# A change to a kernel

A Trainium2 kernel in raw Bass. Each change is traced through the code before it is run; then its result is given, and at the end why.

## The inputs

From the reference program:

~~~python
kernel_name = 'mk_adj_resnorm_d4_adj_r2_8c1f83'
~~~

The reference program's inputs, by name, type and shape:

~~~text
x: float32 [8, 1024, 128]
adj: float32 [8, 1024, 1024]
L0_gnn_Wq: float32 [128, 128]
L0_gnn_bq: float32 [128]
L0_gnn_Wk: float32 [128, 128]
L0_gnn_Wv: float32 [128, 128]
L0_gnn_bv: float32 [128]
L1_gnn_W: float32 [128, 128]
L1_gnn_b: float32 [128]
L2_gnn_W: float32 [128, 128]
L2_gnn_a: float32 [4, 64]
L3_gnn_B: float32 [128, 128]
~~~

## The kernel

This version passes the check below. Parts that the changes do not touch are left out, as marked.

~~~python
from contextlib import ExitStack
import concourse.bass as bass
from concourse import mybir
F32 = mybir.dt.float32
F16 = mybir.dt.float16
BF16 = mybir.dt.bfloat16
ALU = mybir.AluOpType
ACT = mybir.ActivationFunctionType
AX_X = mybir.AxisListType.X
RMAX = bass.bass_isa.ReduceOp.max
P = 128
EPS = 1e-5
# ... lines 13 to 16 left out
STEPS = 4
LOWEST = -3.0e38
TO_EIGHTS = 1.5 * 2.0 ** 26
class Graph:
    def __init__(self, base, turn=None):
        self.base, self.turn = base, turn
        self.parity = base % 2
    def before(self, n=1):
        return Graph(self.base - n, self.turn)
    def count(self, per, k=0):
        n = self.base * per + k
        return n if self.turn is None else self.turn * (2 * per) + n
    def count_own(self, per, k):
        n = (self.base // 2) * per + k
        return n if self.turn is None else self.turn * per + n
def gnn_kernel(nc, x, adj, Wq, bq, Wk, WvT, bv, W1T, b1, W2, a2, B3, out):
    NB, N, D = x.shape
    T = N // P
    H = a2.shape[0]
    DH = D // H
    SCALE = float(D) ** -0.5
    VW = 2 * DH + 2
    HW = DH + 1
    assert D == P and T == 8 and NB % 2 == 0
    x_v = x.rearrange("b (t p) d -> b p t d", p=P)
    adj_v = adj.rearrange("b (t p) m -> b p t m", p=P)
    out_v = out.rearrange("b (t p) d -> b p t d", p=P)
# ... lines 44 to 50 stand in the diff
    soft = [("st", g) for g in range(T)]
    between_scores = s_groups[5:] + at[4:] + [None]
    first_between = s_groups[5:] + at[0:5]
    softmax = [group for pair in zip(soft, between_scores) for group in pair if group]
    first_softmax = [group for pair in zip(soft, first_between) for group in pair]
    gat = [("mask", 0), ("mask", 1)] + [("c", g) for g in range(2 * H)]
# ... lines 57 to 67 stand in the diff
    assert len(ORDER["full"]) % SLOTS == 0
    SHIFT = {"first": -len(ORDER["first"]) % SLOTS, "full": 0, "last": 0}
    OLDER = ("x2T", "wh", "sj", "mask", "c", "out3")
    ctx = ExitStack()
    with ctx:
        def sb(name, shape, dt):
            return ctx.enter_context(nc.sbuf_tensor(name, shape, dt))
        def sem(name):
            return ctx.enter_context(nc.semaphore(name))
# ... lines 77 to 80 left out
        C_OF = [cmat[:, 0, :, :], cmat[:, 1, :, :], maskb[:, :, :], cmat[:, 0, :, :]]
        C_LAST = [cmat[:, 0, :, :], cmat[:, 1, :, :], adjTs[NB % 2][:, :, :], maskb[:, :, :]]
# ... lines 83 to 85 left out
        VALS = {"full": values_in(cmat[:, 1, :, :]), "last": values_in(adjs[NB % 2][:, :, :])}
# ... lines 87 to 92 left out
        x3 = sb("x3", [P, T, D], F32)
# ... lines 94 to 96 left out
        x2T = sb("x2T", [P, N], F32)
        agg1T, agg3T = qT, x2T
        vparts = sb("vparts", [P, T, H, 3, VW], BF16)
# ... lines 100 to 104 left out
        wh = sb("wh", [P, T, D + 2 * H], F32)
        sjrow = sb("sjrow", [P, 2, N], F32)
        steps = sb("steps", [P, STEPS, N], BF16)
# ... lines 108 to 117 left out
        wq_s = sb("wq_s", [P, D], F32)
        wk_s = sb("wk_s", [P, D], F32)
        wqk = sb("wqk", [P, D], F32)
# ... lines 121 to 123 left out
        wext = sb("wext", [P, D + 2 * H], F32)
        bv_s = sb("bv_s", [P, D], F32)
        b1_s = sb("b1_s", [P, D], F32)
        bqcol = sb("bqcol", [P, 2], F32)
# ... lines 128 to 141 left out
        steepsi = sb("steepsi", [P, T, H], F32)
        minussi = sb("minussi", [P, T, H], F32)
# ... lines 144 to 149 left out
        Z = ctx.enter_context(nc.psum_tensor("Z", [P, 2, 512], F32))
        qk_in = sem("qk_in")
# ... lines 152 to 159 left out
        dve_init = sem("dve_init")
        pool_init = sem("pool_init")
        act_init = sem("act_init")
        wqk_full = sem("wqk_full")
        full = {n: sem(f"{n}_full") for n in
                ("xT", "q", "v", "at", "s", "st", "agg1", "out1", "x2T", "wh", "sj", "mask", "c", "agg3", "out3")}
        read = {n: sem(f"{n}_read") for n in full if n != "out3"}
# ... lines 167 to 177 left out
        sj_in = [sem("sj_in0"), sem("sj_in1")]
# ... lines 179 to 192 left out
        minussi_made = sem("minussi_made")
# ... lines 194 to 196 left out
        vals_made = sem("vals_made")
        high_made = sem("high_made")
# ... lines 199 to 204 stand in the diff
        last_num = sem("last_num")
        rgat_made = sem("rgat_made")
# ... lines 207 to 214 left out
            return slot_[:, :, :].rearrange("p b (a c) -> p (b a) c", a=2)
        def whole(slot_):
# ... lines 217 to 222 stand in the diff
            with engine.Fori(0, NB // 2 - 2) as turn:
                step("full", Graph(2, turn))
                step("full", Graph(3, turn))
            step("full", Graph(NB - 2))
            step("full", Graph(NB - 1))
            step("last", Graph(NB))
        @block.sync
        def _(sp):
            def load(dst, src, loaded):
                sp.dma_start(dst, src).then_inc(loaded, 16)
            def on_all_partitions(row, n):
                return row.rearrange("(a d) -> a d", a=1).broadcast_to([P, n])
            load(x0[:, :, :], x_v[0], x_in)
            load(wq_s[:, :], Wq, qk_in)
            load(wk_s[:, :], Wk, qk_in)
            load(bqcol[:, 0:1], bq.rearrange("(p a) -> p a", a=1), qk_in)
            load(wv_s[:, :], WvT, wv_in)
            load(bv_s[:, :], on_all_partitions(bv, D), bv_in)
            load(wext[:, 0:D], W2, heads_in)
            load(csum[:, 0, :, :].rearrange("p t c -> p (t c)")[:, 0:2 * D],
                 a2.rearrange("(a h) c -> a (h c)", a=1).broadcast_to([P, 2 * D]), heads_in)
# ... lines 244 to 246 left out
            def number(g):
                return g.base if g.turn is None else g.turn * 2 + g.base
            def spread_sj(o):
                sp.wait_ge(read["sj"], o.count(1, 1))
                sp.dma_start(sj_dram, sjT).then_inc(sj_kept, 16)
                sp.wait_ge(sj_kept, o.count(16, 16))
            def fetch_sj(kind, o, h):
                if h >= 2:
                    sp.wait_ge(step_made, o.count(H * T, sum(1 for tile in STEP_TILES[kind] if tile[0] < h - 1)))
                    if kind == "last":
                        sp.wait_ge(c_made, o.count(H * T, (h - 1) * T))
                sp.dma_start(sjrow[:, h % 2, :], sj_dram[h:h + 1, :].broadcast_to([P, N])).then_inc(sj_in[h % 2], 16)
            def store(g):
                for k in range(2):
                    ts = slice(4 * k, 4 * k + 4)
                    sp.wait_ge(normed[3], g.count(2, k + 1))
                    sp.dma_start(out_v[number(g)][:, ts, :], x3[:, ts, :]).then_inc(stored, 16)
            def step(kind, g):
# ... lines 265 to 276 stand in the diff
            program(sp, step)
            store(Graph(NB - 1))
            sp.wait_ge(stored, 32 * NB)
        @block.gpsimd
        def _(pool):
            def load_adj(g):
                n = g.base if g.turn is None else g.turn * 2 + g.base
# ... lines 284 to 294 stand in the diff
            pool.memset(vv[:, :, D:D + 1], 1.0).then_inc(pool_init, 1)
            pool.wait_ge(pool_init, 3)
            pool.wait_ge(bv_in, 16)
            def bias_x0(g):
                pool.wait_ge(full["xT"], g.count(1, 1))
                pool.tensor_tensor(x0[:, :, :], x0[:, :, :], bv_s[:, :].unsqueeze(1).broadcast_to([P, T, D]),
# ... lines 301 to 322 left out
            def norm_apply(layer, g, xn, k):
                ts = slice(4 * k, 4 * k + 4)
                pool.tensor_tensor(xn[:, ts, :], xn[:, ts, :], meanvar[:, layer, ts, 0:1].broadcast_to([P, 4, D]),
                                   ALU.subtract).then_inc(centred, 1)
                pool.wait_ge(centred, g.count(2, k + 1))
                pool.tensor_tensor(xn[:, ts, :], xn[:, ts, :], rstd[:, layer, ts].unsqueeze(2).broadcast_to([P, 4, D]),
                                   ALU.mult).then_inc(normed[layer], 1)
# ... lines 330 to 333 left out
            def values_of(kind, o, n):
                vals, hs = VALS[kind], PIECES[kind][n]
                if n == 0:
                    pool.wait_ge(ex_made, o.count(1, 1))
                    pool.nop(nofuse=True)
                    for m in range(2):
                        pool.tensor_copy(vals[:, :, :, m * HW + DH], ex[:, m, :, :]).then_inc(vals_made, 1)
                heads = wh[:, :, 0:D].rearrange("p t (h d) -> p t h d", h=H)
                for m in range(2):
                    at = m * HW
                    pool.tensor_tensor(vals[:, :, hs, at:at + DH], heads[:, :, hs, :],
                                       ex[:, m, :, hs].unsqueeze(3).broadcast_to([P, T, hs.stop - hs.start, DH]),
                                       ALU.mult).then_inc(vals_made, 1)
# ... lines 347 to 353 stand in the diff
                pieces = len(PIECES[kind])
# ... lines 355 to 365 stand in the diff
                    pool.wait_ge(read["c"], o.count(2 * H, 2 * h + 2))
                    if h == 0:
                        pool.wait_ge(read["mask"], o.count(2, 2))
# ... lines 369 to 372 left out
                    f = [ex[:, 2 + n, :, h].unsqueeze(2).broadcast_to([P, T, HW]) for n in range(2)]
                    pool.tensor_tensor(num[:, :, :], msum[:, :, h * HW:(h + 1) * HW], cs[:, :, HW:VW], ALU.subtract)\
# ... lines 375 to 380 left out
            def add_diagonal(g):
                pool.wait_ge(full["agg1"], g.count(2, 2))
# ... lines 383 to 386 left out
            def step(kind, g):
# ... lines 388 to 395 left out
                if kind != "first":
# ... lines 397 to 399 left out
                    if o.turn is not None or o.base < NB - 2:
                        pool.wait_ge(full["c"], o.count(2 * H, 2 * H))
                        load_adj(Graph(o.base + 2, o.turn))
                if kind != "last":
                    degree_of(g)
                if kind != "first":
                    for k in range(2):
                        pool.wait_ge(split3, o.count(10, 5 * k + 1))
                        norm_apply(2, o, x3, k)
                if kind != "last":
                    for k in range(2):
                        rstd_of(1, g, [k])
            program(pool, step)
# ... lines 413 to 422 stand in the diff
                    act.wait_ge(degrees, g.count(3))
                for t in range(T):
                    if t >= STEPS:
                        act.wait_ge(rowsums, g.count(T, t - STEPS + 1))
                    act.activation(steps[:, t % STEPS, :], adjs[g.parity][:, t, :], ACT.Copy,
                                   accum_out=rowacc[:, t:t + 1]).then_inc(rowsums, 1)
            def take(kind, g, name, k, dst, src):
                act.wait_ge(full[name], g.count(PER[name], k + 1))
                return act.activation(dst, src, ACT.Copy)
            def make_maskb(g, tiles):
                for t in tiles:
                    if t == 0:
                        act.wait_ge(full["st"], g.count(T))
                        if g.turn is not None or g.base > 1:
                            act.wait_ge(full["c"], g.before().count(2 * H, -2))
                    if t % 4 == 0:
                        act.wait_ge(adj_in[g.parity][t // 4], g.count_own(16, 16))
                    act.activation(maskb[:, t, :], adjs[g.parity][:, t, :], ACT.Copy, bias=-NEG, scale=NEG)\
                        .then_inc(maskb_made, 1)
            def take_sums(name, g, dst, halves=range(2)):
                for c in halves:
                    act.wait_ge(full[name], g.count(2, c + 1))
                    act.activation(dst[:, c * 512:(c + 1) * 512], Z[:, c, :], ACT.Copy).then_inc(read[name], 1)
            def take_group(kind, g, name, k):
                o = g.before()
                src = slot(kind, name, k)
# ... lines 449 to 454 stand in the diff
                    take(kind, g, name, k, vv[:, :, 0:D], by_tile(src)).then_inc(read[name], 1)
                elif name == "at":
                    take(kind, g, name, k, adjTs[g.parity][:, k, :], whole(src)).then_inc(read[name], 1)
                elif name == "x2T":
                    take(kind, o, name, k, x2T[:, :], whole(src)).then_inc(read[name], 1)
                elif name == "wh":
# ... lines 461 to 466 stand in the diff
                act.activation(ex[:, :, :, :], exin[:, :, :, :], ACT.Exp).then_inc(ex_made, 1)
            def step_tile(kind, o, n):
                h, t = STEP_TILES[kind][n]
# ... lines 470 to 477 stand in the diff
                act.wait_ge(full["st"], g.count(T, n + 1))
                if g.turn is not None or g.base > 0 or n >= 2:
                    act.wait_ge(probs_used, g.count(T, n - 1))
                act.activation(probs[:, n % 2, :, :], slot(kind, "st", n)[:, :, :], ACT.Exp).then_inc(read["st"], 1)
            def step(kind, g):
                o = g.before()
                for name, k in {"first": first_opening, "full": opening, "last": heads_last}[kind]:
# ... lines 485 to 488 left out
                else:
                    for n in range(T):
                        exp_tile(kind, g, n)
                        if kind == "first":
                            take_group(kind, g, *first_between[n])
                        elif n < T - 1:
# ... lines 495 to 501 left out
                    if kind == "first":
                        for k in range(5, T):
                            take_group(kind, g, "at", k)
                if kind != "first":
                    for n in range(made, len(STEP_TILES[kind])):
# ... lines 507 to 516 stand in the diff
            program(act, step)
        @block.vector
        def _(dve):
            dve.wait_ge(ident_made, 2)
            dve.tensor_copy(ident16[:, :], identf[:, :]).then_inc(dve_init, 1)
            def project_heads():
                dve.wait_ge(heads_in, 32)
                heads = wext[:, 0:D].rearrange("p (h d) -> p h d", h=H)
                for n in range(2):
                    dve.tensor_tensor(rest[:, n * D:(n + 1) * D].rearrange("p (h d) -> p h d", h=H), heads,
                                      abc[:, :, n, :], ALU.mult).then_inc(dve_init, 1)
                for n in range(2):
                    dve.wait_ge(dve_init, 2 + n)
                    dve.tensor_reduce(wext[:, D + n * H:D + (n + 1) * H],
                                      rest[:, n * D:(n + 1) * D].rearrange("p (h d) -> p h d", h=H), AX_X, ALU.add)\
                        .then_inc(dve_init, 1)
                dve.wait_ge(dve_init, 5)
# ... lines 534 to 539 left out
            def guards(kind, g, tiles):
                for n in range(tiles.start, tiles.stop + 2):
                    if n < tiles.stop:
                        row_maximum(kind, g, n)
                    if tiles.start < n <= tiles.stop:
                        t = n - 1
                        dve.wait_ge(read["s"], g.count(T, t + 1))
# ... lines 547 to 553 left out
            def row_maximum(kind, g, t):
# ... lines 555 to 558 left out
                dve.tensor_tensor_reduce(out=s, in0=s, in1=maskb[:, t, :], scale=1.0, scalar=LOWEST,
                                         op0=ALU.add, op1=ALU.max, accum_out=smax[:, t:t + 1]).then_inc(read["s"], 1)
            def guard_heads(o):
                si = wh[:, :, D:D + H]
                sj = wh[:, :, D + H:D + 2 * H]
                m = mall[:, :].unsqueeze(1).broadcast_to([P, T, H])
                dve.wait_ge(read["wh"], o.count(2, 2))
                dve.tensor_reduce(mloc[:, :], si.rearrange("p t h -> p h t"), AX_X, ALU.max).then_inc(mloc_made, 1)
                dve.tensor_scalar(steepsi[:, :, :], si, STEEP, None, ALU.mult)
                dve.tensor_scalar(minussi[:, :, :], si, -1.0, None, ALU.mult).then_inc(minussi_made, 1)
                dve.wait_ge(mall_made, o.count(1, 1))
                dve.tensor_tensor(exin[:, 0, :, :], si, m, ALU.subtract).then_inc(exin_made, 1)
                dve.tensor_tensor(wsj[:, :, :], sj, m, ALU.add).then_inc(exin_made, 1)
# ... lines 572 to 578 left out
            def take_part(kind, o, n, part):
                hs = PIECES[kind][n]
# ... lines 581 to 587 stand in the diff
                c_of = (C_OF if kind == "full" else C_LAST)[h]
                if kind == "full":
                    if h == 1:
                        dve.wait_ge(low_made, o.count(NP, NP))
                    elif h == 2 and (o.turn is not None or o.base < NB - 1):
                        dve.wait_ge(full["st"], o.count(T, 2 * T))
                    elif h == 3:
                        dve.wait_ge(full["c"], o.count(2 * H, 2))
                for t in tiles:
                    if (h, t) in STEP_TILES[kind]:
                        n = STEP_TILES[kind].index((h, t))
                        dve.wait_ge(step_made, o.count(H * T, n + 1))
# ... lines 600 to 607 stand in the diff
            def context(g, k):
                zq = quarters(Z)
                dve.wait_ge(probs_used, g.count(T, 4 * k + 4))
                dve.reciprocal(rden[:, 4 * k:4 * k + 4], zq[:, :, D]).then_inc(rden_made, 1)
                dve.wait_ge(rden_made, g.count(2, k + 1))
                if k == 0:
                    dve.wait_ge(x0_biased, g.count(1, 1))
                for j in range(4):
                    t = 4 * k + j
                    ins = dve.scalar_tensor_tensor(x1[:, t, :], zq[:, j, 0:D], rden[:, t:t + 1], x0[:, t, :],
                                                   ALU.mult, ALU.add)
                ins.then_inc(y_made[0], 1)
            def norm_stats(layer, g, xn, k):
                dve.wait_ge(y_made[layer], g.count(2, k + 1))
                for t in range(4 * k, 4 * k + 4):
                    ins = dve.bn_stats(stats[:, t, :], xn[:, t, :])
                ins.then_inc(stats_made[layer], 1)
                dve.wait_ge(stats_made[layer], g.count(2, k + 1))
                dve.nop(nofuse=True)
                for t in range(4 * k, 4 * k + 4):
                    ins = dve.bn_aggr(meanvar[:, layer, t, :], stats[:, t, :])
                ins.then_inc(meanvar_made[layer], 1)
            def norm_apply(layer, g, xn, k):
                dve.wait_ge(rstd_made[layer], g.count(2, k + 1))
                for t in range(4 * k, 4 * k + 4):
                    ins = dve.tensor_scalar(xn[:, t, :], xn[:, t, :], meanvar[:, layer, t, 0:1], rstd[:, layer, t:t + 1],
                                            ALU.subtract, ALU.mult)
                ins.then_inc(normed[layer], 1)
            def split_half(parts, k, src, done, g, per, at):
# ... lines 637 to 640 left out
                dve.tensor_tensor(left, src, parts[:, 0, ts, :], ALU.subtract).then_inc(done, 1)
# ... lines 642 to 644 left out
                dve.tensor_tensor(parts[:, 2, ts, :], left, parts[:, 1, ts, :], ALU.subtract).then_inc(done, 1)
# ... lines 646 to 660 left out
            def sums_of_masks(kind, o, k):
                dve.wait_ge(full["mask"], o.count(2, k + 1))
                if k == 0 and kind != "last":
                    dve.wait_ge(probs_used, o.count(T, 2 * T))
                dve.tensor_copy(msum[:, 4 * k:4 * k + 4, :], quarters(slot(kind, "mask", k))[:, :, 0:H * HW])\
                    .then_inc(read["mask"], 1)
            def sums_of_head(kind, o, h, k):
# ... lines 668 to 672 left out
                dve.tensor_reduce(csum[:, h % 2, 4 * k:4 * k + 4, :], src, AX_X, ALU.add).then_inc(read["c"], 1)
            def combine_last_head(kind, o, k):
                h, ts = H - 1, slice(4 * k, 4 * k + 4)
                sums = quarters(slot(kind, "c", 2 * h + k))
                if k == 0:
                    dve.wait_ge(read["mask"], o.count(2, 2))
# ... lines 679 to 683 left out
                dve.tensor_tensor(num2[:, ts, :], sums[:, :, 0:HW], f[0], ALU.mult).then_inc(read["c"], 1)
# ... lines 685 to 687 left out
                dve.wait_ge(read["c"], o.count(2 * H, 2 * h + k + 1))
# ... lines 689 to 706 left out
            def layer1_out(kind, g, k):
# ... lines 708 to 710 left out
                if k == 0:
                    dve.wait_ge(degrees, g.count(3, 3))
                    if kind == "first":
# ... lines 714 to 717 left out
                ins.then_inc(read["out1"], 1)
                dve.wait_ge(read["out1"], g.count(2, k + 1))
# ... lines 720 to 722 left out
            def layer3_out(kind, o, k):
                s = by_tile(slot(kind, "out3", k))
                dve.wait_ge(full["out3"], o.count(2, k + 1))
                dve.wait_ge(normed[2], o.count(2, k + 1))
                for j in range(4):
                    t = 4 * k + j
# ... lines 729 to 765 stand in the diff
                sums_of_head(kind, o, 2, 1)
                head_out(o, 1)
                head_out(o, 2)
                for k in range(2):
                    combine_last_head(kind, o, k)
                    head_out(o, 3, slice(4 * k, 4 * k + 4))
                    norm_stats(2, o, x3, k)
                split_x3(o, 0)
                split_x3(o, 1)
            def step(kind, g):
                o = g.before()
                if kind == "last":
# ... lines 778 to 780 left out
                    for k in range(2):
                        layer3_out(kind, o, k)
                        norm_stats(3, o, x3, k)
                    norm_apply(3, o, x3, 0)
                    norm_apply(3, o, x3, 1)
                    return
                dve.wait_ge(read["xT"], g.count(1, 1))
# ... lines 788 to 790 left out
                dve.wait_ge(read["q"], g.count(1, 1))
# ... lines 792 to 818 left out
                if kind == "full":
                    mins(kind, o, 0, range(7, T))
                    mins(kind, o, 1)
                norm_apply(0, g, x1, 0)
                context(g, 1)
                norm_stats(0, g, x1, 1)
                if kind == "full":
                    sums_of_masks(kind, o, 0)
                    mins(kind, o, 2)
                    sums_of_masks(kind, o, 1)
                norm_apply(0, g, x1, 1)
# ... lines 830 to 833 left out
                if kind == "full":
                    sums_of_head(kind, o, 0, 1)
                    mins(kind, o, 3, range(0, 4))
                    sums_of_head(kind, o, 1, 0)
                    mins(kind, o, 3, range(4, T))
                    sums_of_head(kind, o, 1, 1)
                    last_heads(kind, o)
# ... lines 841 to 861 stand in the diff
                    (was, j), of = ORDER[kind][n - SLOTS], g
                elif kind == "first":
                    return slot(kind, name, k)
                elif g.turn is None and g.base == 1:
                    (was, j), of = ORDER["first"][n - SLOTS], g.before()
                else:
                    (was, j), of = ORDER["full"][n - SLOTS], g.before()
                if was in OLDER:
                    of = of.before()
                if was == "out3":
                    pe.wait_ge(y_made[3], of.count(2, j + 1))
                else:
                    pe.wait_ge(read[was], of.count(PER[was], j + 1))
                return slot(kind, name, k)
            def transposes(kind, g, h, name, src):
                s = whole(claim(kind, h, name, 0))
# ... lines 878 to 880 left out
            def project(kind, g, name):
                if name == "xT":
# ... lines 883 to 888 stand in the diff
                        last = pe.matmul(s[:, c, :], wqk[:, :], xT[:, c * 512:(c + 1) * 512], start=True, stop=True)
                    last.then_inc(full["q"], 1)
                else:
                    s = by_tile(claim(kind, g, "v", 0))
                    if kind == "first":
                        pe.wait_ge(wv_in, 16)
                    for t in range(T):
                        last = pe.matmul(s[:, t, :], xT[:, t * P:(t + 1) * P], wv_s[:, :], start=True, stop=True)
                    last.then_inc(full["v"], 1)
# ... lines 898 to 903 stand in the diff
                    last = pe.matmul(s[:, t, :], adjs[g.parity][:, t, m * P:(m + 1) * P], ident16[:, :],
                                     start=True, stop=True)
# ... lines 906 to 915 left out
            def head_inputs(kind, g, name, k):
                o = g.before()
                if name == "x2T":
                    pe.wait_ge(normed[1], o.count(2, 2))
                    transposes(kind, o, g, "x2T", x2)
                elif name == "wh":
                    s = quarters(claim(kind, g, "wh", k))
                    pe.wait_ge(read["x2T"], o.count(1, 1))
                    for j in range(4):
                        t = 4 * k + j
# ... lines 926 to 931 stand in the diff
                        last = pe.matmul(s[0:H, c, :], wext[:, D + H:D + 2 * H], x2T[:, c * 512:(c + 1) * 512],
                                         start=True, stop=True)
                    last.then_inc(full["sj"], 1)
            def scores(kind, g, n):
                c = n // 4
# ... lines 937 to 942 stand in the diff
                        pe.matmul(s[:, j, q * P:(q + 1) * P], maskb[:, 4 * c + q, kt * P:(kt + 1) * P],
                                  ident16[:, :], start=q == 0, stop=False, skip_group_check=True)
# ... lines 945 to 955 stand in the diff
                        pe.wait_ge(read["agg1"], g.count(1))
                elif n == 4:
                    pe.wait_ge(y_made[0], g.count(2, 1))
                pe.wait_ge(read["st"], g.count(T, n + 1))
                for j in range(2):
                    kt = 2 * (n % 4) + j
                    for q in range(4):
                        last = pe.matmul(zq[:, q, 0:D + 1], probs[:, n % 2, j, q * P:(q + 1) * P], vv[:, kt, :],
                                         start=kt == 0 and q % 2 == 0, stop=kt == T - 1, skip_group_check=True)
                last.then_inc(probs_used, 1)
            def mask_sums(kind, g, k):
# ... lines 967 to 973 stand in the diff
                        for part in range(3):
                            last = pe.matmul(s[:, j, 0:H * HW], adjs[o.parity][:, t, jt * P:(jt + 1) * P],
                                             vparts[:, t, :, part, HW:VW], start=t == 0 and part == 0,
                                             stop=t == T - 1 and part == 2)
                last.then_inc(full["mask"], 1)
            def head_sums(kind, g, n):
                o = g.before()
                h = n // 2
                c_of = (C_OF if kind == "full" else C_LAST)[h]
                s = quarters(claim(kind, g, "c", n))
                for j in range(4):
                    jt = 4 * (n % 2) + j
# ... lines 986 to 992 stand in the diff
                            last = pe.matmul(s[:, j, 0:3 * VW], c_tile, vparts[:, t, h, :, :], start=t == 0, stop=t == T - 1)
                        else:
                            for part in range(3):
                                last = pe.matmul(s[:, j, 0:VW], c_tile, vparts[:, t, h, part, :],
                                                 start=t == 0 and part == 0, stop=t == T - 1 and part == 2)
                last.then_inc(full["c"], 1)
            def aggregate(kind, g, of, agg, out, parts, mat, second_half, aggT, weights, inside=None):
                for c in range(2):
                    for t in range(T):
                        if c == 0 and t == 4:
                            pe.wait_ge(*second_half)
                        for part in range(3):
                            last = pe.matmul(Z[:, c, :], parts[:, part, t, :], mat[:, t, c * 512:(c + 1) * 512],
                                             start=t == 0 and part == 0, stop=t == T - 1 and part == 2)
# ... lines 1007 to 1011 left out
            def times_weights(kind, g, of, agg, out, aggT, weights, k):
                s = by_tile(claim(kind, g, out, k))
                pe.wait_ge(read[agg], of.count(2, k + 1))
# ... lines 1015 to 1018 left out
            def layer1(kind, g):
                pe.wait_ge(split1, g.count(8, 4))
                pe.wait_ge(y_made[0], g.count(2, 2))
                pe.wait_ge(read["at"], g.count(T, T))
                aggregate(kind, g, g, "agg1", "out1", parts1, adjTs[g.parity], (split1, g.count(8, 8)), agg1T, w1_s)
            def finish_layer1(kind, g):
                times_weights(kind, g, g, "agg1", "out1", agg1T, w1_s, 1)
            def layer3(kind, g):
# ... lines 1027 to 1032 stand in the diff
            def step(kind, g):
                for name, k in {"first": first_opening, "full": opening, "last": heads_last}[kind]:
                    group(kind, g, name, k)
                if kind != "last":
                    between = between_scores if kind == "full" else first_between
                    for n in range(T):
                        scores(kind, g, n)
# ... lines 1040 to 1047 stand in the diff
                    pe.wait_ge(late_in, 48)
                else:
                    for name, k in ORDER[kind]:
                        if name == "mask":
                            mask_sums(kind, g, k)
                        elif name == "c":
# ... lines 1054 to 1056 left out
                if kind == "first":
                    finish_layer1(kind, g)
                    pe.wait_ge(dve_init, 5)
                else:
                    layer3(kind, g)
            def group(kind, g, name, k):
                if name in ("xT", "q", "v"):
                    project(kind, g, name)
                elif name == "at":
# ... lines 1066 to 1096 left out
~~~

## The check

Each version is built for the chip and then run in the instruction-level simulator with its race detector on. The run must end, and the outputs must be finite and agree with the reference within bounds. A version can fail by a data race, a semaphore race, a deadlock, NaN or inf, wrong values, a read of memory that it has not written, or a refusal by the build. The simulator fills memory that was never written with NaN and refuses most reads of bytes that still belong to an earlier tile.

## Change 1, to the kernel above

~~~diff
--- before.py
+++ after.py
@@ -44,7 +44,7 @@
     sj_dram = nc.dram_tensor("sj_rows", (H, N), F32).ap()
     at, s_groups = [("at", m) for m in range(T)], [("s", t) for t in range(T)]
     heads_up = [("x2T", 0), ("wh", 0), ("wh", 1), ("sj", 0)]
-    heads_last = [("x2T", 0), ("sj", 0), ("wh", 0), ("wh", 1)]
+    heads_last = [("x2T", 0), ("wh", 0), ("wh", 1), ("sj", 0)]
     opening = [("xT", 0), at[0], at[1], ("q", 0), at[2], ("v", 0), s_groups[0], heads_up[0], s_groups[1], at[3],
                s_groups[2], heads_up[1], s_groups[3], heads_up[2], heads_up[3], s_groups[4]]
     first_opening = [("xT", 0), ("q", 0), ("v", 0)] + s_groups[:5]
@@ -57,11 +57,14 @@
     ORDER = {
         "first": first_opening + first_softmax + at[5:] + [("out1", 0), ("out1", 1)],
         "full": opening + softmax + gat + [("out1", 0), ("out1", 1), ("out3", 0), ("out3", 1)],
-        "last": heads_last + gat[2:6] + gat[:2] + gat[6:] + [("out3", 0), ("out3", 1)],
+        "last": heads_last + gat[2:4] + gat[:2] + gat[4:] + [("out3", 0), ("out3", 1)],
     }
     every_tile = [(h, t) for h in range(H) for t in range(T)]
     STEP_TILES = {"full": every_tile, "last": [(h, t) for h, t in every_tile if t % 4 != 3]}
+    ROWS = {"full": [0, 1, 2, 3], "last": [1, 2, 3]}
+    assert H == 4
     NP = 2
+    SPLIT_BY_DVE = {"full": 0, "last": 1}
     PACE = [0, 2, 2, 3, 3, 2, 2, 3]
     PIECES = {"full": [slice(0, H // 2), slice(H // 2, H)], "last": [slice(h, h + 1) for h in range(H)]}
     SLOTS = 3
@@ -199,6 +202,9 @@
         rest_made = sem("rest_made")
         middle_made = sem("middle_made")
         low_made = sem("low_made")
+        first_split = sem("first_split")
+        sjb_full = sem("sjb_full")
+        sjb_read = sem("sjb_read")
         step_made = sem("step_made")
         c_made = sem("c_made")
         num_made = sem("num_made")
@@ -217,6 +223,8 @@
             return slot_[:, :, :].rearrange("p b c -> p (b c)")
         def by_tile(slot_):
             return whole(slot_).rearrange("p (t c) -> p t c", c=P)
+        def rows_in(kind, o, h):
+            return o.count(32, 16 * sum(1 for row in ROWS[kind] if row % 2 == h % 2 and row <= h))
         def program(engine, step):
             step("first", Graph(0))
             step("full", Graph(1))
@@ -265,12 +273,12 @@
                 o = g.before()
                 if kind != "first":
                     spread_sj(o)
-                    fetch_sj(kind, o, 0)
-                    fetch_sj(kind, o, 1)
-                    if g.turn is not None or g.base > 1:
-                        store(o.before())
-                    fetch_sj(kind, o, 2)
-                    fetch_sj(kind, o, 3)
+                    for h in ROWS[kind]:
+                        if kind == "full" and h == 2 and (g.turn is not None or g.base > 1):
+                            store(o.before())
+                        fetch_sj(kind, o, h)
+                if kind == "last":
+                    store(o.before())
                 if kind != "last" and (g.turn is not None or g.base < NB - 1):
                     sp.wait_ge(y_made[0], g.count(2, 2))
                     sp.dma_start(x0[:, :, :], x_v[number(Graph(g.base + 1, g.turn))]).then_inc(x_in, 16)
@@ -284,11 +292,11 @@
                 for k in range(2):
                     ts = slice(4 * k, 4 * k + 4)
                     pool.dma_start(adjs[g.parity][:, ts, :], adj_v[n][:, ts, :]).then_inc(adj_in[g.parity][k], 16)
-            load_adj(Graph(0))
             pool.memset(identf[:, :], 0.0).then_inc(ident_made, 1)
             pool.wait_ge(ident_made, 1)
             pool.affine_select(out=identf[:, :], in_=identf[:, :], compare_op=ALU.not_equal, fill=1.0,
                                base=0, pattern=[[-1, P]], channel_multiplier=1).then_inc(ident_made, 1)
+            load_adj(Graph(0))
             load_adj(Graph(1))
             pool.memset(powers[:, :, 0], -0.5).then_inc(pool_init, 1)
             pool.memset(powers[:, :, 1], -1.0).then_inc(pool_init, 1)
@@ -347,7 +355,7 @@
             def take_off(kind, o, n, minus, into, part_made, made):
                 hs = PIECES[kind][n]
                 v = VALS[kind][:, :, hs, :]
-                pool.wait_ge(part_made, o.count(NP, n + 1))
+                pool.wait_ge(part_made, o.count(NP, n + 1 - SPLIT_BY_DVE[kind]))
                 pool.tensor_tensor(v if into is None else vparts[:, :, hs, into, :], v, vparts[:, :, hs, minus, :],
                                    ALU.subtract).then_inc(made, 1)
             def split_values(kind, o):
@@ -355,11 +363,11 @@
                 for n in range(pieces + 2):
                     if n < pieces:
                         values_of(kind, o, n)
-                    if 1 <= n < pieces + 1:
+                    if 1 + SPLIT_BY_DVE[kind] <= n < pieces + 1:
                         take_off(kind, o, n - 1, 0, None, high_made, rest_made)
                     if n == (1 if kind == "full" else pieces + 1) and (o.turn is not None or o.base > 0):
                         rstd_of(3, o.before())
-                    if n >= 2:
+                    if n >= 2 + SPLIT_BY_DVE[kind]:
                         take_off(kind, o, n - 2, 1, 2, middle_made, low_made)
             def combine_heads(o):
                 for h in range(H - 1):
@@ -413,10 +421,11 @@
             rstd_of(3, Graph(NB - 1))
         @block.scalar
         def _(act):
-            act.wait_ge(wqk_full, 1)
-            act.activation(wqk[:, :], Z[:, 0, 0:D], ACT.Copy)
-            act.activation(bqcol[:, 1:2], Z[:, 1, 0:1], ACT.Copy, scale=SCALE).then_inc(act_init, 1)
-            act.wait_ge(act_init, 1)
+            def take_query_weights():
+                act.wait_ge(wqk_full, 1)
+                act.activation(wqk[:, :], Z[:, 0, 0:D], ACT.Copy)
+                act.activation(bqcol[:, 1:2], Z[:, 1, 0:1], ACT.Copy, scale=SCALE).then_inc(act_init, 1)
+                act.wait_ge(act_init, 1)
             def sum_rows(g):
                 if g.turn is not None or g.base > 0:
                     act.wait_ge(c_made, g.count(H * T))
@@ -449,6 +458,8 @@
                 if name == "xT":
                     take(kind, g, name, k, xT[:, :], whole(src)).then_inc(read[name], 1)
                 elif name == "q":
+                    if kind == "first":
+                        take_query_weights()
                     act.wait_ge(full["q"], g.count(1, 1))
                     act.activation(qT[:, :], whole(src), ACT.Identity, bias=bqcol[:, 1:2], scale=SCALE).then_inc(read["q"], 1)
                 elif name == "v":
@@ -461,6 +472,9 @@
                     take(kind, o, name, k, wh[:, 4 * k:4 * k + 4, :], quarters(src)[:, :, 0:D + 2 * H])\
                         .then_inc(read[name], 1)
                 elif name == "sj":
+                    if kind == "last":
+                        act.wait_ge(sjb_full, 1)
+                        act.activation(sjrow[:, 0, :], whole(Z), ACT.Copy).then_inc(sjb_read, 1)
                     take(kind, o, name, k, sjT, whole(src)[0:H, :]).then_inc(read[name], 1)
             def factors(o):
                 act.wait_ge(exin_made, o.count(5, 5))
@@ -470,8 +484,10 @@
                 if n >= STEPS:
                     was_h, was_t = STEP_TILES[kind][n - STEPS]
                     act.wait_ge(c_made, o.count(H * T, was_h * T + was_t + 1))
-                if t == 0:
-                    act.wait_ge(sj_in[h % 2], o.count(32, 16 * (h // 2) + 16))
+                if t == 0 and h in ROWS[kind]:
+                    act.wait_ge(sj_in[h % 2], rows_in(kind, o, h))
+                elif t == 0:
+                    act.wait_ge(sjb_read, 1)
                 act.activation(steps[:, n % STEPS, :], sjrow[:, h % 2, :], ACT.Relu, bias=steepsi[:, t, h:h + 1],
                                scale=STEEP).then_inc(step_made, 1)
             def exp_tile(kind, g, n):
@@ -507,10 +523,14 @@
                         step_tile(kind, o, n)
                 if kind != "last":
                     sum_rows(g)
-                    take_sums("agg1", g, agg1T)
-                more = kind != "last" and (g.turn is not None or g.base < NB - 1)
+                    if kind == "first":
+                        for c in range(2):
+                            make_maskb(Graph(1), range(4 * c, 4 * c + 4))
+                            take_sums("agg1", g, agg1T, [c])
+                    else:
+                        take_sums("agg1", g, agg1T)
                 for c in range(2):
-                    if more:
+                    if kind == "full" and (g.turn is not None or g.base < NB - 1):
                         make_maskb(Graph(g.base + 1, g.turn), range(4 * c, 4 * c + 4))
                     if kind != "first":
                         take_sums("agg3", o, agg3T, [c])
@@ -581,7 +601,7 @@
                 if part == 0:
                     dve.wait_ge(vals_made, o.count(2 + 2 * NP, 2 * n + 4))
                 else:
-                    dve.wait_ge(rest_made, o.count(NP, n + 1))
+                    dve.wait_ge(rest_made, o.count(NP, n + 1 - SPLIT_BY_DVE[kind]))
                 dve.tensor_copy(vparts[:, :, hs, part, :], VALS[kind][:, :, hs, :])\
                     .then_inc((high_made, middle_made)[part], 1)
             def mins(kind, o, h, tiles=range(T)):
@@ -600,8 +620,10 @@
                         dve.tensor_tensor(c_of[:, t, :], steps[:, n % STEPS, :], adjs[o.parity][:, t, :], ALU.min)\
                             .then_inc(c_made, 1)
                     else:
-                        dve.wait_ge(sj_in[h % 2], o.count(32, 16 * (h // 2) + 16))
-                        if h == 0:
+                        if h in ROWS[kind]:
+                            dve.wait_ge(sj_in[h % 2], rows_in(kind, o, h))
+                        else:
+                            dve.wait_ge(sjb_read, 1)
                             dve.wait_ge(minussi_made, o.count(1, 1))
                         dve.scalar_tensor_tensor(c_of[:, t, :], sjrow[:, h % 2, :], minussi[:, t, h:h + 1],
                                                  adjs[o.parity][:, t, :], ALU.is_ge, ALU.mult).then_inc(c_made, 1)
@@ -729,37 +751,45 @@
                     ins = dve.scalar_tensor_tensor(x3[:, t, :], s[:, j, :], dcol[o.parity][:, t:t + 1], x3[:, t, :],
                                                    ALU.mult, ALU.add)
                 ins.then_inc(y_made[3], 1)
-            def finish_layer3(g):
-                norm_stats(3, g, x3, 0)
-                norm_stats(3, g, x3, 1)
-                norm_apply(3, g, x3, 0)
-                norm_apply(3, g, x3, 1)
+            def split_first_piece(o):
+                v = VALS["last"][:, :, 0, :]
+                part = [vparts[:, :, 0, n, :] for n in range(3)]
+                dve.wait_ge(vals_made, o.count(2 + 2 * NP, 4))
+                dve.tensor_copy(part[0], v).then_inc(first_split, 1)
+                dve.wait_ge(first_split, 1)
+                dve.tensor_tensor(v, v, part[0], ALU.subtract).then_inc(first_split, 1)
+                dve.wait_ge(first_split, 2)
+                dve.tensor_copy(part[1], v).then_inc(first_split, 1)
+                dve.wait_ge(first_split, 3)
+                dve.tensor_tensor(part[2], v, part[1], ALU.subtract).then_inc(first_split, 1)
             def layer2_of_last(o):
                 kind = "last"
-                mins(kind, o, 0, range(0, 2))
-                take_part(kind, o, 0, 0)
-                mins(kind, o, 0, range(2, 4))
+                mins(kind, o, 0, range(0, 3))
+                split_first_piece(o)
+                mins(kind, o, 0, range(3, 6))
                 take_part(kind, o, 1, 0)
-                take_part(kind, o, 0, 1)
-                mins(kind, o, 0, range(4, T))
+                mins(kind, o, 0, range(6, T))
                 take_part(kind, o, 2, 0)
                 take_part(kind, o, 1, 1)
-                mins(kind, o, 1, range(0, 4))
+                mins(kind, o, 1, range(0, 2))
                 take_part(kind, o, 3, 0)
                 take_part(kind, o, 2, 1)
-                mins(kind, o, 1, range(4, T))
+                mins(kind, o, 1, range(2, 5))
                 take_part(kind, o, 3, 1)
-                finish_layer3(o.before())
+                mins(kind, o, 1, range(5, T))
                 sums_of_head(kind, o, 0, 0)
                 sums_of_head(kind, o, 0, 1)
-                mins(kind, o, 2, range(0, 4))
+                norm_stats(3, o.before(), x3, 0)
+                norm_stats(3, o.before(), x3, 1)
+                mins(kind, o, 2)
+                sums_of_masks(kind, o, 0)
+                norm_apply(3, o.before(), x3, 0)
+                norm_apply(3, o.before(), x3, 1)
+                mins(kind, o, 3, range(0, 4))
+                sums_of_masks(kind, o, 1)
                 sums_of_head(kind, o, 1, 0)
-                mins(kind, o, 2, range(4, T))
+                mins(kind, o, 3, range(4, T))
                 sums_of_head(kind, o, 1, 1)
-                mins(kind, o, 3, range(0, 4))
-                sums_of_masks(kind, o, 0)
-                mins(kind, o, 3, range(4, T))
-                sums_of_masks(kind, o, 1)
             def last_heads(kind, o):
                 head_out(o, 0)
                 sums_of_head(kind, o, 2, 0)
@@ -841,21 +871,24 @@
                 for k in range(2):
                     layer1_out(kind, g, k)
                     norm_stats(1, g, x2, k)
-                if kind == "full":
+                final = g.turn is None and g.base == NB - 1
+                if kind == "full" and not final:
                     layer3_out(kind, o, 0)
                     layer3_out(kind, o, 1)
                 norm_apply(1, g, x2, 0)
                 norm_apply(1, g, x2, 1)
+                if final:
+                    layer3_out(kind, o, 0)
+                    layer3_out(kind, o, 1)
             program(dve, step)
         @block.tensor
         def _(pe):
             pe.wait_ge(ident_made, 2)
-            pe.wait_ge(qk_in, 48)
-            pe.matmul(Z[:, 0, 0:D], wq_s[:, :], wk_s[:, :], start=True, stop=True)
-            pe.matmul(Z[:, 1, 0:1], wk_s[:, :], bqcol[:, 0:1], start=True, stop=True).then_inc(wqk_full, 1)
-            pe.wait_ge(act_init, 1)
-            pe.wait_ge(dve_init, 1)
-            pe.wait_ge(pool_init, 3)
+            def query_weights():
+                pe.wait_ge(qk_in, 48)
+                pe.matmul(Z[:, 0, 0:D], wq_s[:, :], wk_s[:, :], start=True, stop=True)
+                pe.matmul(Z[:, 1, 0:1], wk_s[:, :], bqcol[:, 0:1], start=True, stop=True).then_inc(wqk_full, 1)
+                pe.wait_ge(act_init, 1)
             def claim(kind, g, name, k):
                 n = ORDER[kind].index((name, k))
                 if n >= SLOTS:
@@ -883,6 +916,8 @@
                     pe.wait_ge(x_in, g.count(16, 16))
                     transposes(kind, g, g, "xT", x0)
                 elif name == "q":
+                    if kind == "first":
+                        query_weights()
                     s = claim(kind, g, "q", 0)
                     pe.wait_ge(read["xT"], g.count(1, 1))
                     for c in range(2):
@@ -898,6 +933,8 @@
             def transpose_adj(kind, g, m):
                 s = by_tile(claim(kind, g, "at", m))
                 if m == 0:
+                    if kind == "first":
+                        pe.wait_ge(dve_init, 1)
                     for half in adj_in[g.parity]:
                         pe.wait_ge(half, g.count_own(16, 16))
                 for t in range(T):
@@ -926,6 +963,12 @@
                         last = pe.matmul(s[:, j, 0:D + 2 * H], x2T[:, t * P:(t + 1) * P], wext[:, :], start=True, stop=True)
                     last.then_inc(full["wh"], 1)
                 else:
+                    if kind == "last":
+                        pe.wait_ge(read["agg3"], o.count(2))
+                        for c in range(2):
+                            last = pe.matmul(Z[:, c, :], wext[:, D + H:D + H + 1].broadcast_to([P, P]),
+                                             x2T[:, c * 512:(c + 1) * 512], start=True, stop=True)
+                        last.then_inc(sjb_full, 1)
                     s = claim(kind, g, "sj", 0)
                     pe.wait_ge(read["x2T"], o.count(1, 1))
                     for c in range(2):
@@ -937,6 +980,8 @@
                 s = claim(kind, g, "st", n)
                 for j in range(2):
                     kt = 2 * (n % 4) + j
+                    if kind == "first" and n == 0 and j == 0:
+                        pe.wait_ge(dve_init, 1)
                     if n % 4 == 0 and j == 0:
                         pe.wait_ge(guarded, g.count(T, 4 * c + 4))
                     for q in range(4):
@@ -945,11 +990,13 @@
                     last = pe.matmul(s[:, j, :], xT[:, kt * P:(kt + 1) * P], qT[:, c * 512:(c + 1) * 512],
                                      start=False, stop=True, skip_group_check=True)
                 last.then_inc(full["st"], 1)
-            def context(g, n):
+            def context(kind, g, n):
                 c = n // 4
                 zq = quarters(Z)
                 if n == 0:
                     pe.wait_ge(read["v"], g.count(1, 1))
+                    if kind == "first":
+                        pe.wait_ge(pool_init, 3)
                     if g.turn is not None or g.base > 1:
                         pe.wait_ge(read["agg3"], g.before(2).count(2, 2))
                     if g.turn is not None or g.base > 0:
@@ -967,7 +1014,7 @@
                 o = g.before()
                 s = quarters(claim(kind, g, "mask", k))
                 if k == 0:
-                    pe.wait_ge(low_made, o.count(NP, len(PIECES[kind])))
+                    pe.wait_ge(low_made, o.count(NP, len(PIECES[kind]) - SPLIT_BY_DVE[kind]))
                 for j in range(4):
                     jt = 4 * k + j
                     for t in range(T):
@@ -986,7 +1033,10 @@
                     for t in range(T):
                         if n % 2 == 0 and j == 0:
                             if kind == "last" and t == 0:
-                                pe.wait_ge(low_made, o.count(NP, h + 1))
+                                if h == 0:
+                                    pe.wait_ge(first_split, 4)
+                                else:
+                                    pe.wait_ge(low_made, o.count(NP, h))
                             pe.wait_ge(c_made, o.count(H * T, h * T + t + 1))
                         c_tile = c_of[:, t, jt * P:(jt + 1) * P]
                         if h < H - 1:
@@ -1027,6 +1077,8 @@
                 o = g.before()
                 pe.wait_ge(split3, o.count(10, 5))
                 pe.wait_ge(diag_added, o.count(1, 1))
+                if kind == "last":
+                    pe.wait_ge(sjb_read, 1)
                 aggregate(kind, g, o, "agg3", "out3", parts3, adjTs[o.parity], (split3, o.count(10, 10)), agg3T, b3_s,
                           None if kind == "last" else lambda: finish_layer1(kind, g))
                 times_weights(kind, g, o, "agg3", "out3", agg3T, b3_s, 1)
@@ -1040,8 +1092,8 @@
                         if between[n]:
                             group(kind, g, *between[n])
                         if n >= 1:
-                            context(g, n - 1)
-                    context(g, T - 1)
+                            context(kind, g, n - 1)
+                    context(kind, g, T - 1)
                 if kind == "first":
                     for m in range(5, T):
                         transpose_adj(kind, g, m)
~~~

### Trace

1. Hunks in order.
- `heads_last` becomes x2T, wh0, wh1, sj. "last" becomes x2T 0, wh0 1, wh1 2, sj 3, c0 4, c1 5, mask0 6, mask1 7, c2..c7 8-13, out3 14-15, on three PSUM slots.
- `ROWS`, `SPLIT_BY_DVE`, `rows_in` and semaphores `first_split`, `sjb_full`, `sjb_read` are new.
- SP: "last" fetches rows 1, 2, 3 only and stores after them.
- Pool: `load_adj(Graph(0))` comes later; `take_off` skips piece 0 in "last".
- ACT: query weights move into group q; sjrow slot 0 is filled from Z in "last"; "first" interleaves `make_maskb` with agg1.
- DVE: `split_first_piece`, a new `layer2_of_last`, and `layer3_out` later in the final full step.
- PE: start-up waits move; a broadcast matmul writes Z; wait counts change.

2. Start-up. PE now runs xT before `query_weights()`. xT needs identf, and `pe.wait_ge(ident_made, 2)` remains. At q, PE waits qk_in 48, writes Z[:,0,0:D] and Z[:,1,0:1], then waits act_init 1. ACT takes xT, then q: `act.wait_ge(wqk_full, 1)`, two copies, act_init. Both sides meet in the order xT, q, so there is no cycle. The next write of Z is `context`, which follows act_init on PE.

3. Does ident16 have an ordered reader everywhere? Its printed readers are `transpose_adj` and `scores`. In "first", scores n=0 comes before at0, and it waits dve_init 1 before its first matmul; at0 waits again. The raw "s" matmuls are left out; `row_maximum` adds the mask on DVE, so nothing printed puts ident16 there. The ones column of vv is read only by `context`, which waits pool_init 3 at n=0.

4. ACT in "first": `make_maskb(Graph(1), 0..3)` waits full["st"] 8 and adj_in[1][0] 16. The DMA is issued at Pool start with no wait. PE's st matmuls, which read maskb, are done at st 8; DVE's reads come before them through `guarded`. PE's agg1 c=0 only waits in Z for ACT's read. The later loop skips "first", so maskb for Graph(1) is made once, 8 tiles, as before.

5. Z broadcast in "last". With o = NB-1, `pe.wait_ge(read["agg3"], o.count(2))` is 2(NB-1): every agg3 read of graphs 0..NB-2. The preceding agg1 of NB-1 was read before that agg3. The matmul reads x2T before the printed `read["x2T"]` wait of sj; is x2T written? wh0 and wh1 now precede sj on PE, and wh waits `read["x2T"], o.count(1, 1)`. That closes it. wext is covered by dve_init 5.

6. Operand legality: stationary [128,128] fp32 with column step 0, moving 512 fp32, one bank per matmul, K = 128. The partition dim is kept. Column D+H is head 0's sj weight, so each output partition carries sj of head 0. The Trainium skill puts one matmul output in one bank; each `Z[:, c, :]` is 2 KiB exactly.

7. sjrow slot 0. ACT writes it after sjb_full 1. Earlier readers of slot 0 are the full steps' ACT tiles of h=0 and h=2, whose `c_made` count ACT has awaited in `sum_rows`; the earlier DMA into it was awaited by ACT. Readers for h=0: ACT step tiles wait sjb_read 1 at t=0; DVE tiles 3 and 7 wait sjb_read and minussi_made. Then row 2's DMA overwrites it: SP waits step_made with 6 tiles of h=0 and c_made 8. Both engines' reads are finished. PE's next Z write, agg3, waits sjb_read 1.

8. `rows_in`: full gives 16, 16, 32, 32 for h=0..3, the old values. Last gives h=1 16, h=2 16, h=3 32, over 32(NB-1). DMAs on slot 0: one; slot 1: two, and row 3 is fetched only after c_made 16, so row 1 has landed. No wait can be met by the wrong increment.

9. Split counts in "last", offsets from 2(NB-1). Pool: n=2 does rest of piece 1 (high 1), n=3 rest of 2 and low of 1, n=4 rest of 3 and low of 2, n=5 rstd_of(3) then low of 3. DVE's `take_part` order is high 1, 2, middle 1, high 3, middle 2, middle 3; its waits are rest 1, 2, 3. `take_off(..., 1, 2, ...)` waits middle 1, 2, 3. All agree. `split_first_piece` waits vals_made 4: two ones-copies plus two products of piece 0. Each step waits first_split 1, 2, 3, and the arithmetic is the same high, remainder, middle, low.

10. Readers of vparts: c0 waits first_split 4; c2, c4, c6 wait low 1, 2, 3; mask waits low 3, and PE has already passed first_split 4 at c0, which comes first in the new order. Old vparts reads of NB-2 by the mask and c matmuls ended before DVE consumed those sums.

11. Cycle hunt. DVE: mins 0, mins 1, then sums c0, c1. PE makes c0 from first_split 4 and c_made 8 with slots of wh0, wh1 free. DVE then runs norm_stats(3) twice; Pool's rstd_of(3) proceeds, then low 3. PE mask0 claims sj's slot, mask1 claims c0's; DVE has read c0. DVE's mins 2 needs row 2 (c_made 8), and `sums_of_masks(0)` follows. c3 claims mask0, c4 claims mask1 with h=2 made. DVE reads mask1 before c2, c3, as PE makes them. mins 3 needs row 3: SP issues it at c_made 16, before `store(o.before())`, which waits for norm_apply(3). Had the store stood before row 2, mins 2 would have blocked; it does not stand there. c7 needs c4's slot, read in `last_heads`. No cycle appears.

12. Final full step: `layer3_out` goes after norm_apply(1). Pool's rstd_of(1) depends on split3 and layer 1 statistics, not on y_made[3]. PE in "last" claims out1's slot for x2T, then waits y_made[3] for wh0 and wh1, which DVE gives without needing them. mins 2 into adjTs[NB%2] still follows `layer3_out`, which waits full["out3"], after agg3 had read adjTs. maskb as C_LAST[3] has no writer left.

13. `head_out` overwriting x3 against the later store: its lines are left out, so its wait on `stored` cannot be seen. The store no longer precedes row 2, and SP reaches it with no dependence on head_out.

14. Forecast: no fault was found on printed lines. The riskiest new access is the broadcast through Z into sjrow slot 0; it is closed by `pe.wait_ge(read["agg3"], o.count(2))`, wh's x2T wait and `pe.wait_ge(sjb_read, 1)`. Remaining doubt lies with the step-0 stationary operand and the unseen x3 and ident16 lines. The version should pass.

Verdict before the run: it passes the check (chance of passing: 83 in 100).

### Result

The version passed the check.

## Why change 1 passed

A near version failed with a data race:

~~~text
PsumBankConflict: PSUM bank conflict (core 0): DVE READ(Z) and the earlier Activation READ(Z) both use PSUM bank 6, partitions 0-31, and nothing orders them: the earlier instruction is Activation instruction #574 and engine DVE is only synchronized with Activation instructions through #571.
Prior Instruction I-2117 : ACT Activation wait:S[c_made]>=226 out=[dt.bfloat16@steps_set+1024:[[4096, 128], [1, 1024]]] in=[dt.float32@Z_set:[[1024, 128], [1, 1024]], dt.float32@steepsi_set+24:[[32, 128], [1, 1]], 100000000000000000000, 0] func=ActivationFunctionType.Relu  update:S[step_made]++1
[cut]
~~~

From that version to this one (the hunks that bear on the fault; 2 others are left out):

~~~diff
--- before.py
+++ after.py
@@ -205,4 +205,5 @@
         first_split = sem("first_split")
         sjb_full = sem("sjb_full")
+        sjb_read = sem("sjb_read")
         step_made = sem("step_made")
         c_made = sem("c_made")
@@ -225,6 +226,4 @@
         def rows_in(kind, o, h):
             return o.count(32, 16 * sum(1 for row in ROWS[kind] if row % 2 == h % 2 and row <= h))
-        def row_of(kind, h):
-            return whole(Z) if kind == "last" and h == 0 else sjrow[:, h % 2, :]
         def program(engine, step):
             step("first", Graph(0))
@@ -474,4 +473,7 @@
                         .then_inc(read[name], 1)
                 elif name == "sj":
+                    if kind == "last":
+                        act.wait_ge(sjb_full, 1)
+                        act.activation(sjrow[:, 0, :], whole(Z), ACT.Copy).then_inc(sjb_read, 1)
                     take(kind, o, name, k, sjT, whole(src)[0:H, :]).then_inc(read[name], 1)
             def factors(o):
@@ -486,6 +488,6 @@
                     act.wait_ge(sj_in[h % 2], rows_in(kind, o, h))
                 elif t == 0:
-                    act.wait_ge(sjb_full, 1)
-                act.activation(steps[:, n % STEPS, :], row_of(kind, h), ACT.Relu, bias=steepsi[:, t, h:h + 1],
+                    act.wait_ge(sjb_read, 1)
+                act.activation(steps[:, n % STEPS, :], sjrow[:, h % 2, :], ACT.Relu, bias=steepsi[:, t, h:h + 1],
                                scale=STEEP).then_inc(step_made, 1)
             def exp_tile(kind, g, n):
@@ -622,7 +624,7 @@
                             dve.wait_ge(sj_in[h % 2], rows_in(kind, o, h))
                         else:
-                            dve.wait_ge(sjb_full, 1)
+                            dve.wait_ge(sjb_read, 1)
                             dve.wait_ge(minussi_made, o.count(1, 1))
-                        dve.scalar_tensor_tensor(c_of[:, t, :], row_of(kind, h), minussi[:, t, h:h + 1],
+                        dve.scalar_tensor_tensor(c_of[:, t, :], sjrow[:, h % 2, :], minussi[:, t, h:h + 1],
                                                  adjs[o.parity][:, t, :], ALU.is_ge, ALU.mult).then_inc(c_made, 1)
             def context(g, k):
~~~

The risky place is the last graph's head-0 row, built in PSUM tensor Z and needed by both ACT and DVE. In the printed h=0 tiles DVE reads the row itself at t=3 and t=7; ACT reads it for the others.

The near version let both engines read Z through `row_of`. Its message names an ACT Relu waiting `c_made`>=226 = 7*32+2, with bias at `steepsi_set+24`: h=0, t=6, the sixth tile (n=5). That tile is #574, so with consecutive numbering #571 is t=2, the last tile DVE had waited for. DVE was then likely at t=3. `sjb_full` ordered both engines after PE but not against each other, so both used bank 6, partitions 0-31. The message states the deciding rule: two unordered reads by different engines on one PSUM bank and quadrant conflict. The Trainium skill agrees that a ScalarE read with a VectorE read on one bank and quadrant raises a collision; this version on a chip is not run.

Here `act.activation(sjrow[:, 0, :], whole(Z), ACT.Copy).then_inc(sjb_read, 1)` makes ACT the row's only reader in Z. ACT and DVE then read SBUF `sjrow[:, h % 2, :]`; DVE waits `dve.wait_ge(sjb_read, 1)`, and ACT waits the same value at t=0.

The trace in hindsight. The forecast was right. Steps 5 and 7 decided it by following Z into `sjrow` slot 0 and out through `sjb_read`. Step 7 puts the DVE readers at tiles 3 and 7 correctly, but no step says that ACT alone may read the row in Z, or raises a bank conflict between two readers, which is what the near version hit.

Step 4 is false in "issued at Pool start with no wait": `load_adj(Graph(1))` follows `pool.wait_ge(ident_made, 1)`. The ordering it argued still holds.

The counts of steps 8, 9 and 11 recount correctly. Step 9 misnames two of its four: the "ones-copies" are `pool.tensor_copy` copies of `ex`, and the count of 4 stands. Step 13 rested on left-out `head_out` lines; step 3 left the raw score matmuls unseen. The pass settles these and the step-0 stationary operand for the checker, not for the chip.

To carry over. When a change feeds a PSUM row to two engines, check that the engines' reads of that bank are ordered with each other, not only after the matmul; a copy to SBUF by one engine, with a semaphore for the other, removes the conflict.
